# A change to a kernel

A Trainium2 kernel in Tile for eight cores. Each change is traced through the code before it is run; then its result is given, and at the end why.

## The inputs

From the reference program:

~~~python
kernel_name = 'mk_sandwich_d1_jaxref_r4_623ace'
~~~

The reference program's inputs, by name, type and shape, before any split over the cores:

~~~text
L0_attn_x: bfloat16 [2, 2048, 256]
L0_attn_ln1_g: bfloat16 [256]
L0_attn_ln1_b: bfloat16 [256]
L0_attn_ln2_g: bfloat16 [256]
L0_attn_ln2_b: bfloat16 [256]
L0_attn_time_decay: bfloat16 [256]
L0_attn_time_first: bfloat16 [256]
L0_attn_time_mix_k: bfloat16 [256]
L0_attn_time_mix_v: bfloat16 [256]
L0_attn_time_mix_r: bfloat16 [256]
L0_attn_att_Wk: bfloat16 [256, 256]
L0_attn_att_Wv: bfloat16 [256, 256]
L0_attn_att_Wr: bfloat16 [256, 256]
L0_attn_att_Wo: bfloat16 [256, 256]
L0_attn_cm_k: bfloat16 [256]
L0_attn_cm_r: bfloat16 [256]
L0_attn_ffn_Wk: bfloat16 [1024, 256]
L0_attn_ffn_Wr: bfloat16 [256, 256]
L0_attn_ffn_Wv: bfloat16 [256, 1024]
L0_ffn_ln1_g: bfloat16 [256]
L0_ffn_ln1_b: bfloat16 [256]
L0_ffn_ln2_g: bfloat16 [256]
L0_ffn_ln2_b: bfloat16 [256]
L0_ffn_Wq: bfloat16 [256, 256]
L0_ffn_Wk: bfloat16 [256, 256]
L0_ffn_Wv: bfloat16 [256, 256]
L0_ffn_Wo: bfloat16 [256, 256]
L0_ffn_Wg: bfloat16 [256, 8]
L0_ffn_W1: bfloat16 [8, 256, 1024]
L0_ffn_b1: bfloat16 [8, 1024]
L0_ffn_W2: bfloat16 [8, 1024, 256]
L0_ffn_b2: bfloat16 [8, 256]
~~~

## The kernel

This version passes the check below. Parts that the changes do not touch are left out, as marked.

~~~python
import contextlib
import math
import ml_dtypes
import numpy as np
from concourse import bass, mybir
F = mybir.dt.float32
HB = mybir.dt.bfloat16
FH = mybir.dt.float16
AF = mybir.ActivationFunctionType
ALU = mybir.AluOpType
AX = mybir.AxisListType
PSUM = bass.MemoryType.PSUM
EPS = 1e-5
GAMMA = 3.4
L_LO, L_HI = 1e-28, 1e30
NEG = -1e38
LS, LS_LN = 2.0 ** -40, -40 * math.log(2.0)
def input_shard_spec():
    return {}
def _tables():
    tab = np.zeros((8, 26), np.float32)
    for pid in range(8):
# ... lines 23 to 32 left out
def kernel(tc, ins, outs):
    nc = tc.nc
    out = outs[0]
    A = lambda n: ins["L0_attn_" + n]
    B = lambda n: ins["L0_ffn_" + n]
    ALL = [list(range(8))]
    V, S, G, T, SY = nc.vector, nc.scalar, nc.gpsimd, nc.tensor, nc.sync
# ... lines 40 to 51 left out
    with tc.tile_pool(name="cp", bufs=1) as cp, contextlib.ExitStack() as _stk:
        astk = contextlib.ExitStack()
        ap = astk.enter_context(tc.tile_pool(name="ap", bufs=1))
        xf = A("x")[:, :, :].rearrange("b t c -> (b t) c")
        def wload(name, src, eng, rows, pool=cp):
            t = pool.tile([128, rows // 128, src.shape[1]], HB, name=name)
            eng.dma_start(out=t[:], in_=src[:, :].rearrange("(n p) c -> p n c", p=128))
            return t
        identb = cp.tile([128, 128], HB, name="identb")
        S.dma_start(out=identb[:], in_=c_eyeb[:, :])
# ... lines 62 to 65 left out
        xo = cp.tile([128, 4, 256], HB, name="xo")
        xh = cp.tile([2, 256], HB, name="xh")
# ... lines 68 to 72 left out
        tab = cp.tile([128, 26], F, name="tab")
        perm = cp.tile([2, 2], HB, name="perm")
        SY.dma_start(out=perm[:], in_=c_perm[:, :])
        SY.dma_start(out=tab[:], in_=c_tab[bass.ds(pid, 1), :].to_broadcast([128, 26]))
        prow = cp.tile([7, 256], HB, name="prow")
        prow2 = cp.tile([8, 256], HB, name="prow2")
# ... lines 79 to 86 left out
        iota = ap.tile([128, 513], F, name="iota")
# ... lines 88 to 91 left out
        fv_r = wload("fv_r", A("ffn_Wv"), SY, 256, ap)
        ind8t = cp.tile([128, 32], HB, name="ind8t")
        SY.dma_start(out=ind8t[:], in_=c_ind8[:, :])
        floor = cp.tile([64, 1], F, name="floor")
# ... lines 96 to 98 left out
        wv = wload("wv", B("Wv"), SY, 256)
        wo = wload("wo", B("Wo"), SY, 256)
        wg = wload("wg", B("Wg"), SY, 256)
        b1r = cp.tile([64, 128], HB, name="b1r")
        SY.dma_start(out=b1r[:], in_=B("b1")[:, :].rearrange("e (n f) -> (e n) f", f=128))
        b2t = cp.tile([8, 256], HB, name="b2t")
        SY.dma_start(out=b2t[:], in_=B("b2")[:, :])
        y = cp.tile([128, 4, 256], F, name="y")
        z0 = cp.tile([128, 4, 256], F, name="z0")
        hmask, hneg = tab[:, 24:25], tab[:, 25:26]
        def bn(pool, src, n, P=128, tag=""):
            mv = pool.tile([P, n, 2], F, name="mv" + tag)
            for i in range(n):
                st = pool.tile([P, 6], F, name="st" + tag, bufs=4)
                V.bn_stats(st[:], src(i))
                V.bn_aggr(mv[:, i, :], st[:])
            return mv
        def rstd(pool, mv, n, scale, bias, P=128, tag=""):
            r = pool.tile([P, n], F, name="rs" + tag)
            S.activation(r[:], mv[:, :, 1], AF.Ln, scale=scale, bias=bcol(bias)[:P, :])
            S.activation(r[:], r[:], AF.Exp, scale=-0.5)
            return r
        bc = {}
        def bcol(v):
            if v not in bc:
                t = cp.tile([128, 1], F, name="bc%d" % len(bc))
                V.memset(t[:], v)
                bc[v] = t
            return bc[v]
# ... lines 128 to 134 left out
        onesb = cp.tile([128, 128], HB, name="onesb")
        V.memset(onesb[:], 1.0)
        Kt = cp.tile([128, 8, 512], FH, name="Kt")
        Qt = cp.tile([128, 8, 512], FH, name="Qt")
        wz = ap.tile([128, 512], HB, name="wz")
        V.memset(wz[:], 0.0)
        Va = cp.tile([128, 8, 4, 2, 32], FH, name="Va")
# ... lines 142 to 146 left out
        with astk, tc.tile_pool(name="aps", bufs=1, space=PSUM) as pp:
            def tp():
                return pp.tile([128, 2, 512], FH, name="tp", bufs=2)
            def mm():
                return pp.tile([128, 512], F, name="mm", bufs=4)
            identh = cp.tile([128, 128], FH, name="identh")
# ... lines 153 to 158 left out
            def parts(mvx, sx, n, P, tag):
                nm = ap.tile([P, n], F, name="nm" + tag)
                V.scalar_tensor_tensor(nm[:], mvx[:, :, 0], -1.0, sx[:], op0=ALU.mult, op1=ALU.mult)
                res = []
                for q, src in enumerate((sx, nm)):
                    hb = ap.tile([P, n], HB, name="hb%d%s" % (q, tag))
                    lo = ap.tile([P, n], F, name="lo%d%s" % (q, tag))
                    V.tensor_copy(hb[:], src[:])
                    V.tensor_sub(lo[:], src[:], hb[:])
                    res += [src, lo]
                return res
            pk = parts(mv, s2, 4, 128, "a")
            pkh = parts(mvh, s2h, 1, 2, "h")
            dg = ap.tile([128, 4, 4, 128], HB, name="dg")
# ... lines 173 to 175 left out
            dgh = ap.tile([2, 4, 2], HB, name="dgh")
            for q in range(4):
                V.tensor_scalar(dgh[:, q, :], perm[:], pkh[q][:, 0:1], None, op0=ALU.mult)
            ptp = pp.tile([128, 2, 16], HB, name="sm", bufs=1)
            for ct in range(2):
                T.transpose(ptp[:, ct, 0:7], prow[:, ct * 128:(ct + 1) * 128], identb[:7, :7])
            pT = cp.tile([128, 2, 16], F, name="pT")
            pT2 = cp.tile([128, 2, 8], F, name="pT2")
            V.tensor_copy(pT[:, :, 0:7], ptp[:, :, 0:7])
            par = lambda i, ct: pT[:, ct, i:i + 1] if i < 7 else pT2[:, ct, i - 7:i - 6]
            wdec = cp.tile([128, 2], F, name="wdec")
            S.activation(wdec[:], pT[:, :, 5], AF.Exp)
            V.tensor_scalar(wdec[:], wdec[:], -1.0, None, op0=ALU.mult)
            C1, C2 = 25.0, 55.0
            uc = cp.tile([128, 2], F, name="uc")
            V.tensor_scalar(uc[:], pT[:, :, 6], C1, None, op0=ALU.add)
            zps = [mm(), mm()]
            zph = pp.tile([128, 2, 2], F, name="sm", bufs=1)
            for ct in range(2):
                cs_ = slice(ct * 128, (ct + 1) * 128)
                for i in range(4):
                    for q in range(4):
                        T.matmul(zps[ct][:, i * 128:(i + 1) * 128], lhsT=xo[:, i, cs_] if q < 2 else onesb[:], rhs=dg[:, i, q, :],
                                 start=q == 0, stop=q == 3)
                for q in range(4):
                    T.matmul(zph[:, ct, :], lhsT=xh[:, cs_] if q < 2 else onesb[0:2, :], rhs=dgh[:, q, :], start=q == 0, stop=q == 3)
            iw = ap.tile([128, 2, 513], F, name="iw")
            for ot in range(2):
                S.activation(iw[:, ot], iota[:], AF.Copy, scale=wdec[:, ot:ot + 1])
            def wT(dst_fn, src, nrow, ncol):
                for ct in range(ncol):
                    for r0 in range(0, nrow, 4):
                        n = min(4, nrow - r0)
                        t = pp.tile([128, 512], HB, name="tw", bufs=2, tag="tp")
                        for r in range(n):
                            T.transpose(t[:, r * 128:(r + 1) * 128], src[:, r0 + r, ct * 128:(ct + 1) * 128], identb[:])
                        dst_fn(ct, r0 * 128, n * 128, t)
            wT3 = ap.tile([128, 3, 2, 256], HB, name="wT3")
            for j, wr_ in enumerate((wk_r, wv_r, wr_r)):
                wT(lambda ct, o, n, t, j=j: S.copy(wT3[:, j, ct, :], t[:, :256]), wr_, 2, 2)
            xaT = ap.tile([128, 2, 514], F, name="xaT")
            for ct in range(2):
                V.tensor_scalar(xaT[:, ct, 0:2], zph[:, ct, :], par(0, ct), par(1, ct), op0=ALU.mult, op1=ALU.add)
            V.tensor_scalar(xaT[:, :, 0:2], xaT[:, :, 0:2], hmask, None, op0=ALU.mult)
            S.activation(xaT[:, 0, 2:514], zps[0][:], AF.Identity, scale=par(0, 0), bias=par(1, 0))
            V.tensor_scalar(xaT[:, 1, 2:514], zps[1][:], par(0, 1), par(1, 1), op0=ALU.mult, op1=ALU.add)
            df = ap.tile([128, 2, 513], F, name="df")
            x32 = ap.tile([128, 2, 2, 513], F, name="x32")
            xhi = ap.tile([128, 3, 2, 513], FH, name="xhi")
            xlo = ap.tile([128, 2, 2, 513], FH, name="xlo")
# ... lines 226 to 232 left out
            kS = ap.tile([128, 2, 513], F, name="kS")
            vS = ap.tile([128, 2, 513], F, name="vS")
            er = ap.tile([128, 2, 513], F, name="er")
            psh = pp.tile([128, 6], F, name="sm", bufs=1)
# ... lines 237 to 260 left out
            wps = pp.tile([128, 512], F, name="wps", bufs=1)
            for _ in range(30):
                T.matmul(wps[:], lhsT=wz[:, 0:128], rhs=wz[:], start=True, stop=True)
            st = ap.tile([128, 3, 2, 513], F, name="st")
# ... lines 265 to 271 left out
            e1 = ap.tile([128, 2, 511], F, name="e1")
            e2 = ap.tile([128, 2, 511], F, name="e2")
            e2v = ap.tile([128, 2, 511], F, name="e2v")
# ... lines 275 to 285 left out
            sm = ap.tile([128, 3, 2], F, name="smr")
            V.tensor_copy(sm[:], st[:, :, :, 512])
            sall = ap.tile([128, 8, 3, 2], F, name="sall")
# ... lines 289 to 292 left out
            m1 = ap.tile([128, 2, 513], F, name="m1")
            E2 = ap.tile([128, 2, 513], F, name="E2")
# ... lines 295 to 306 left out
            cw = ap.tile([128, 2, 8], F, name="cw")
            for ot in range(2):
                V.scalar_tensor_tensor(cw[:, ot, :], tab[:, 0:8], wdec[:, ot:ot + 1], tab[:, 16:24], op0=ALU.mult, op1=ALU.add)
            pall = ap.tile([128, 2, 8], F, name="pall")
            V.tensor_add(pall[:], cw[:], sall[:, :, 2, :].rearrange("p r o -> p o r"))
            pm = ap.tile([128, 2], F, name="pm")
# ... lines 313 to 319 left out
            ab = ap.tile([128, 2, 2], F, name="ab")
            V.tensor_mul(pall[:], pall[:], tab[:, 8:16].unsqueeze(1).to_broadcast([128, 2, 8]))
            for s_ in range(2):
                abx = ap.tile([128, 2, 8], F, name="abx", bufs=2)
                V.tensor_mul(abx[:], pall[:], sall[:, :, s_, :].rearrange("p r o -> p o r"))
                V.reduce_sum(ab[:, s_, :], abx[:], axis=AX.X)
            rw = ap.tile([128, 2, 513], FH, name="rw")
            for ot in range(2):
                V.scalar_tensor_tensor(d1[:, ot], E[:, ot], ab[:, 1, ot:ot + 1], d1[:, ot], op0=ALU.mult, op1=ALU.add)
                S.activation(d1[:, ot], d1[:, ot], AF.Ln, scale=LS, bias=bcol(LS)[:, :])
                V.scalar_tensor_tensor(n1[:, ot], E[:, ot], ab[:, 0, ot:ot + 1], n1[:, ot], op0=ALU.mult, op1=ALU.add)
                V.tensor_add(d1[:, ot], d1[:, ot], er[:, ot])
                S.activation(d1[:, ot], d1[:, ot], AF.Exp, scale=-1.0, bias=bcol(LS_LN)[:, :])
                V.tensor_mul(rw[:, ot], n1[:, ot], d1[:, ot])
            ptp2 = pp.tile([128, 2, 8], HB, name="sm", bufs=1)
            for ct in range(2):
                T.transpose(ptp2[:, ct, :], prow2[:, ct * 128:(ct + 1) * 128], identb[:8, :8])
            V.tensor_copy(pT2[:], ptp2[:])
            V.tensor_copy(identh[:], identb[:])
            b1p = pp.tile([128, 64], HB, name="tw", bufs=2, tag="tp")
            T.transpose(b1p[:], b1r[:], identb[:64, :64])
            b1T = cp.tile([128, 64], F, name="b1T")
            V.tensor_copy(b1T[:], b1p[:])
            woT = ap.tile([128, 2, 256], HB, name="woT")
            wT(lambda ct, o, n, t: S.copy(woT[:, ct, o:o + n], t[:, :n]), wo_r, 2, 2)
            fkT = ap.tile([128, 2, 1024], HB, name="fkT")
            wT(lambda ct, o, n, t: S.mul(fkT[:, ct, o:o + n], t[:, :n], 0.0625), fk_r, 8, 2)
            frT = ap.tile([128, 2, 256], HB, name="frT")
            wT(lambda ct, o, n, t: S.copy(frT[:, ct, o:o + n], t[:, :n]), fr_r, 2, 2)
            fvT = ap.tile([128, 8, 256], HB, name="fvT")
            c256 = ap.tile([128, 1], F, name="c256")
            V.tensor_scalar(c256[:], ab[:, 0, 0:1], 0.0, 256.0, op0=ALU.mult, op1=ALU.add)
            wT(lambda ct, o, n, t: S.activation(fvT[:, ct, o:o + n], t[:, :n], AF.Copy, scale=c256[:, :]), fv_r, 2, 8)
            x0 = y
            x0h = ap.tile([2, 256], F, name="x0h")
            nm1 = ap.tile([128, 4], F, name="nm1")
            nm1h = ap.tile([2, 1], F, name="nm1h")
# ... lines 357 to 360 left out
            x0b = ap.tile([128, 2, 4, 256], FH, name="x0b")
            G.tensor_copy(x0b[:, 0], x0[:])
            G.tensor_sub(x0b[:, 1], x0[:], x0b[:, 0])
            G.tensor_scalar(x0h[:], xh[:], s1h[:], nm1h[:], op0=ALU.mult, op1=ALU.add)
            x1 = z0
            x1h = ap.tile([1, 256], F, name="x1h")
            psx = mm()
            for ot in range(2):
                T.matmul(psx[0:1, :256], lhsT=rw[:, ot, 0:1], rhs=woT[:, ot, :], start=ot == 0, stop=ot == 1)
            V.tensor_add(x1h[:], psx[0:1, :256], x0h[0:1, :])
            xps = []
            for i in range(4):
                ps = mm()
                for q in range(2):
                    T.matmul(ps[:, :256], lhsT=identh[:], rhs=x0b[:, q, i, :], start=q == 0, stop=False)
                for ot in range(2):
                    T.matmul(ps[:, :256], lhsT=rw[:, ot, 1 + i * 128:1 + (i + 1) * 128], rhs=woT[:, ot, :], start=False, stop=ot == 1)
                xps.append(ps)
            mv2h = bn(ap, lambda i: x1h[:, :], 1, P=1, tag="h")
            mv2 = bn(ap, lambda i: xps[i][:, :256], 4, tag="a")
            t2h = rstd(ap, mv2h, 1, 1.0, EPS, P=1, tag="h2")
            t2 = rstd(ap, mv2, 4, 1.0, EPS, tag="a2")
            nm2 = ap.tile([128, 4], F, name="nm2")
            V.scalar_tensor_tensor(nm2[:], mv2[:, :, 0], -1.0, t2[:], op0=ALU.mult, op1=ALU.mult)
            z2 = ap.tile([128, 4, 256], FH, name="zz")
            z2h = ap.tile([1, 256], FH, name="z2h")
            V.tensor_scalar(z2h[:], x1h[:], mv2h[:, 0, 0:1], t2h[:], op0=ALU.subtract, op1=ALU.mult)
            for i in range(4):
                if i % 2:
                    V.tensor_scalar(z2[:, i, :], xps[i][:, :256], t2[:, i:i + 1], nm2[:, i:i + 1], op0=ALU.mult, op1=ALU.add)
                else:
                    S.activation(z2[:, i, :], xps[i][:, :256], AF.Identity, scale=t2[:, i:i + 1], bias=nm2[:, i:i + 1])
            for i in range(4):
                S.copy(x1[:, i, :], xps[i][:, :256])
            xcT = ap.tile([128, 2, 513], FH, name="xcT")
            zt = tp()
            zth = pp.tile([128, 2, 2], FH, name="sm", bufs=1)
            for ct in range(2):
                T.transpose(zth[:, ct, 0:1], z2h[:, ct * 128:(ct + 1) * 128], identh[0:1, 0:1])
                for i in range(4):
                    T.transpose(zt[:, ct, i * 128:(i + 1) * 128], z2[:, i, ct * 128:(ct + 1) * 128], identh[:])
            for ct in range(2):
                V.tensor_scalar(xcT[:, ct, 0:1], zth[:, ct, 0:1], par(7, ct), par(8, ct), op0=ALU.mult, op1=ALU.add)
                if ct:
                    V.tensor_scalar(xcT[:, ct, 1:513], zt[:, ct, :], par(7, ct), par(8, ct), op0=ALU.mult, op1=ALU.add)
                else:
                    S.activation(xcT[:, ct, 1:513], zt[:, ct, :], AF.Identity, scale=par(7, ct), bias=par(8, ct))
            V.tensor_scalar(xcT[:, :, 0:1], xcT[:, :, 0:1], hmask, None, op0=ALU.mult)
            df2 = ap.tile([128, 2, 512], FH, name="df2")
            xk2 = ap.tile([128, 2, 512], FH, name="xk2")
            xr2 = ap.tile([128, 2, 512], FH, name="xr2")
            xr32 = iw[:, :, 0:512]
            for ct in range(2):
                V.tensor_sub(df2[:, ct], xcT[:, ct, 1:513], xcT[:, ct, 0:512])
                V.scalar_tensor_tensor(xk2[:, ct], df2[:, ct], par(9, ct), xcT[:, ct, 0:512], op0=ALU.mult, op1=ALU.add)
            for ct in range(2):
                G.tensor_scalar(xr32[:, ct], df2[:, ct], par(10, ct), 0.0, op0=ALU.mult, op1=ALU.add)
                G.tensor_add(xr2[:, ct], xr32[:, ct], xcT[:, ct, 0:512])
            kk = ap.tile([128, 8, 512], FH, name="kk")
            for h in range(8):
                ps = mm()
                for ct in range(2):
                    T.matmul(ps[:], lhsT=fkT[:, ct, h * 128:(h + 1) * 128], rhs=xk2[:, ct, :], start=ct == 0, stop=ct == 1)
                rl = ap.tile([128, 512], F, name="rl", bufs=3)
                S.activation(rl[:], ps[:], AF.Relu)
                if h % 2:
                    S.activation(kk[:, h, :], rl[:], AF.Square)
                else:
                    V.tensor_mul(kk[:, h, :], rl[:], ps[:])
            sg = ap.tile([128, 4, 256], F, name="sg")
            for i in range(4):
                ps = mm()
                for ct in range(2):
                    T.matmul(ps[:, :256], lhsT=xr2[:, ct, i * 128:(i + 1) * 128], rhs=frT[:, ct, :], start=ct == 0, stop=ct == 1)
                V.tensor_scalar(sg[:, i, :], ps[:, :256], -40.0, None, op0=ALU.max)
                S.activation(sg[:, i, :], sg[:, i, :], AF.Exp, scale=-1.0)
                S.activation(sg[:, i, :], sg[:, i, :], AF.Ln, bias=bcol(1.0)[:, :])
                S.activation(sg[:, i, :], sg[:, i, :], AF.Exp, scale=-1.0)
            x2 = x32[:].rearrange("p a b c -> p (a b c)")[:, 0:1024].rearrange("p (i c) -> p i c", i=4)
            for i in range(4):
                ps = mm()
                for h in range(8):
                    T.matmul(ps[:, :256], lhsT=kk[:, h, i * 128:(i + 1) * 128], rhs=fvT[:, h, :], start=h == 0, stop=h == 7)
                V.tensor_mul(x2[:, i, :], ps[:, :256], sg[:, i, :])
                V.tensor_add(x2[:, i, :], x2[:, i, :], x1[:, i, :])
            def rsm(mvx, i, scale, bias, tag):
                r = ap.tile([128, 2, 2], F, name="rm" + tag, bufs=2)
                S.activation(r[:, 0], mvx[:, i:i + 2, 1], AF.Ln, scale=scale, bias=bcol(bias)[:, :])
                S.activation(r[:, 0], r[:, 0], AF.Exp, scale=-0.5)
                V.scalar_tensor_tensor(r[:, 1], mvx[:, i:i + 2, 0], -1.0, r[:, 0], op0=ALU.mult, op1=ALU.mult)
                return r
            z4 = ap.tile([128, 4, 256], FH, name="zz")
            mv3 = ap.tile([128, 4, 2], F, name="mv3")
            mv4 = ap.tile([128, 4, 2], F, name="mv4")
            zt = tp()
            for i in range(0, 4, 2):
                for k in (i, i + 1):
                    bst = ap.tile([128, 6], F, name="bst", bufs=4)
                    V.bn_stats(bst[:], x2[:, k, :])
                    V.bn_aggr(mv3[:, k, :], bst[:])
                r = rsm(mv3, i, 1.0, EPS, "3")
                for k in (i, i + 1):
                    S.activation(x2[:, k, :], x2[:, k, :], AF.Identity, scale=r[:, 0, k - i:k - i + 1], bias=r[:, 1, k - i:k - i + 1])
                    V.tensor_add(y[:, k, :], x2[:, k, :], xo[:, k, :])
                    bst = ap.tile([128, 6], F, name="bst", bufs=4)
                    V.bn_stats(bst[:], y[:, k, :])
                    V.bn_aggr(mv4[:, k, :], bst[:])
                r = rsm(mv4, i, 1 + EPS, E1, "4")
                for k in (i, i + 1):
                    S.activation(z4[:, k, :], y[:, k, :], AF.Identity, scale=r[:, 0, k - i:k - i + 1], bias=r[:, 1, k - i:k - i + 1])
                for k in (i, i + 1):
                    for ct in range(2):
                        T.transpose(zt[:, ct, k * 128:(k + 1) * 128], z4[:, k, ct * 128:(ct + 1) * 128], identh[:])
                if i == 0:
                    for _ in range(10):
                        T.matmul(wps[:], lhsT=identh[:], rhs=z4[:, 0:2, :], start=True, stop=True)
                r = rsm(mv4, i, 1.0, EPS, "5")
                for k in (i, i + 1):
                    G.tensor_scalar(z0[:, k, :], y[:, k, :], r[:, 0, k - i:k - i + 1], r[:, 1, k - i:k - i + 1], op0=ALU.mult, op1=ALU.add)
            wkg = ap.tile([128, 2, 256], FH, name="wkg")
            for ct in range(2):
                G.tensor_scalar(wkg[:, ct, :], wk[:, ct, :], par(11, ct), 0.0, op0=ALU.mult, op1=ALU.add)
            zT = ap.tile([128, 2, 512], FH, name="zT")
            hT = ap.tile([128, 2, 512], FH, name="hT")
            for ct in range(2):
                S.copy(zT[:, ct, :], zt[:, ct, :])
                V.tensor_scalar(hT[:, ct, :], zt[:, ct, :], par(11, ct), par(12, ct), op0=ALU.mult, op1=ALU.add)
            ks = ap.tile([128, 2, 512], FH, name="ks")
            qs = ap.tile([128, 2, 512], FH, name="qs")
            sqk = ap.tile([128, 2, 512], HB, name="sqk")
            sqq = ap.tile([128, 2, 512], HB, name="sqq")
            vs = ap.tile([128, 8, 4, 32], FH, name="vs")
            sak = ap.tile([128, 2], F, name="sak")
            sakb = ap.tile([128, 2], HB, name="sakb")
            for hl in range(2):
                ps = mm()
                for ct in range(2):
                    T.matmul(ps[:], lhsT=wkg[:, ct, hl * 128:(hl + 1) * 128], rhs=zT[:, ct, :], start=ct == 0, stop=ct == 1)
                V.tensor_copy(ks[:, hl, :], ps[:])
                S.activation(sqk[:, hl, :], ps[:], AF.Square, accum_out=sak[:, hl:hl + 1])
            for hl in range(2):
                ps = mm()
                for ct in range(2):
                    T.matmul(ps[:], lhsT=wq[:, ct, hl * 128:(hl + 1) * 128], rhs=hT[:, ct, :], start=ct == 0, stop=ct == 1)
                V.tensor_scalar(qs[:, hl, :], ps[:], 0.25, None, op0=ALU.mult)
                S.activation(sqq[:, hl, :], ps[:], AF.Square, scale=0.25)
            for i in range(4):
                ps = mm()
                for ct in range(2):
                    T.matmul(ps[:, :256], lhsT=hT[:, ct, i * 128:(i + 1) * 128], rhs=wv[:, ct, :], start=ct == 0, stop=ct == 1)
                src = ps[:, :256].rearrange("p (h s d) -> p s h d", h=2, s=8)
                V.tensor_copy(vs[:, :, i, :].rearrange("p s (h d) -> p s h d", h=2), src)
            nk = ap.tile([64, 1], F, name="nk")
            cs = ap.tile([64, 512], F, name="cs")
            csh = ap.tile([64, 512], FH, name="csh")
            V.tensor_copy(sakb[:], sak[:])
            psn = pp.tile([128, 2], F, name="sm", bufs=1)
            ps = mm()
            for hl in range(2):
                o = slice(32 * hl, 32 * hl + 32)
                T.matmul(psn[o, 0:1], lhsT=ind8t[:], rhs=sakb[:, hl:hl + 1], start=True, stop=True)
            V.tensor_scalar(nk[:], psn[0:64, 0:1], GAMMA * GAMMA / (512.0 * 16.0), None, op0=ALU.mult)
            for hl in range(2):
                o = slice(32 * hl, 32 * hl + 32)
                T.matmul(ps[o, :], lhsT=ind8t[:], rhs=sqq[:, hl, :], start=True, stop=True)
            S.activation(cs[:], ps[0:64, :], AF.Ln, scale=nk[:], bias=bcol(1e-12)[0:64, :])
            S.activation(csh[:], cs[:], AF.Exp, scale=0.5)
            Vr = cp.tile([128, 8, 4, 32], FH, name="Vr")
            with tc.collective(replica_groups=ALL, shared_outs=[Kt[:], Qt[:], Vr[:]], sems=3) as cc:
                def send(dst, row, n, src, sem):
                    for hl in range(2):
                        for base in (0, 64):
                            o = base + 32 * hl + row
                            cc.remote_dma_broadcast_einops(dst[o:o + n], src[:, hl, :], remote_sem=cc.sems[sem],
                                                           rearrange="R (S d) t -> S d R t", sizes=dict(d=n))
                send(Kt, 0, 16, ks, 0)
                send(Qt, 0, 16, qs, 1)
                for hl in range(2):
                    for base in (0, 64):
                        o = base + 32 * hl + 16
                        cc.remote_dma_broadcast_einops(Qt[o:o + 1], csh[32 * hl:32 * hl + 8], remote_sem=cc.sems[1],
                                                       rearrange="R (S d) t -> S d R t", sizes=dict(d=1))
                cc.remote_dma_broadcast_einops(Vr[:], vs[:], remote_sem=cc.sems[2], rearrange="R p S i c -> S p R i c")
                cc.wait_inc(cc.sems[0], 64, acquire=[Kt[:]])
                cc.wait_inc(cc.sems[1], 128, acquire=[Qt[:]])
                cc.wait_inc(cc.sems[2], 16, acquire=[Vr[:]])
        wp = _stk.enter_context(tc.tile_pool(name="wp", bufs=1))
        w1 = wp.tile([128, 8, 2, 1024], HB, name="w1")
        w2 = wp.tile([128, 8, 8, 256], HB, name="w2")
# ... lines 550 to 553 left out
        onesh = wp.tile([128, 1], FH, name="onesh")
        V.memset(onesh[:], 1.0)
        of = out[:, :, :].rearrange("b t c -> (b t) c")
        def attend(bp, good):
            pools = []
            def ms(dt=F):
                return pools[-1].tile([128, 512], dt, name="ms" if dt == F else "mh", bufs=2 if len(pools) == 1 else 8, tag="ms")
            def warm():
                for _ in range(2 if len(pools) == 1 else 0):
                    T.matmul(ms()[:], lhsT=w1[:, 0, 0, 0:128], rhs=w1[:, 0, 0, 0:512], start=True, stop=True)
            def rsq(mv, tag):
                v = bp.tile([128, 3], F, name="rv" + tag, bufs=2)
                iy = bp.tile([128, 1], mybir.dt.int32, name="ri" + tag, bufs=2)
# ... lines 567 to 570 left out
                r = bp.tile([128, 1], F, name="rr" + tag, bufs=2)
# ... lines 572 to 577 left out
            class Q:
                def __init__(q, rd, acc):
                    q.rd, q.last, q.yp = rd, rd == 3, {}
                    ac = bp.tile([64, 8, 128], F, name="ac", bufs=2)
# ... lines 582 to 584 left out
                    q.cl = cl = bp.tile([128, 2, 2, 128], F, name="cl", bufs=2)
# ... lines 586 to 592 left out
                def norm(q):
                    rc = bp.tile([128, 2, 128], F, name="rc", bufs=2)
                    V.reciprocal(rc[:], q.cl[:, 1])
                    q.cn = bp.tile([128, 2, 128], FH, name="cn", bufs=2)
                    V.tensor_mul(q.cn[:], q.cl[:, 0], rc[:])
                def proj(q):
                    q.xb = bp.tile([128, 256], F, name="xb", bufs=2)
                    ps = ms()
                    for hl in range(2):
                        T.matmul(ps[:, :256], lhsT=q.cn[:, hl, :], rhs=wo[:, hl, :], start=hl == 0, stop=hl == 1)
                    V.tensor_add(q.xb[:], ps[:, :256], z0[:, q.rd, :])
                    mv = bn(bp, lambda i: q.xb[:], 1, tag="e")
                    t6 = rsq(mv, "e")
                    q.z5 = bp.tile([128, 256], FH, name="z5", bufs=2)
                    V.tensor_scalar(q.z5[:], q.xb[:], mv[:, 0, 0:1], t6[:], op0=ALU.subtract, op1=ALU.mult)
                def tr(q):
                    zt = ms(FH)
                    q.xt = bp.tile([128, 2, 128], FH, name="xt", bufs=2)
                    for ct in range(2):
                        T.transpose(zt[:, ct * 128:(ct + 1) * 128], q.z5[:, ct * 128:(ct + 1) * 128], identh[:])
                    if q.last:
                        qs_[2].down_add(0)
                    for ct in range(2):
                        V.tensor_scalar(q.xt[:, ct, :], zt[:, ct * 128:(ct + 1) * 128], par(13, ct), par(14, ct), op0=ALU.mult, op1=ALU.add)
                    q.hp = bp.tile([128, 64, 128], FH, name="hp", bufs=2)
                    q.h1 = q.hp
                def route(q):
# ... lines 620 to 622 left out
                    q.lgs = bp.tile([128, 8], F, name="lgs", bufs=2)
                    q.srt = bp.tile([128, 8], F, name="srt", bufs=2)
                    q.wt = bp.tile([128, 8], F, name="wt", bufs=2)
                    hs = bp.tile([128, 1], F, name="hs", bufs=2)
# ... lines 627 to 631 left out
                def weights(q):
                    S.activation(q.wt[:], q.wt[:], AF.Tanh)
                    V.tensor_scalar(q.wt[:], q.wt[:], 0.5, 0.5, op0=ALU.mult, op1=ALU.add)
                    V.scalar_tensor_tensor(q.wt[:], q.lgs[:], q.srt[:, 1:2], q.wt[:], op0=ALU.is_ge, op1=ALU.mult)
                    q.wth = bp.tile([128, 8], FH, name="wth", bufs=2)
                    V.tensor_copy(q.wth[:], q.wt[:])
                def up(q, f4, direct=False):
# ... lines 639 to 651 left out
                    if f4 == 6 and good is not None:
                        gd = bp.tile([128, 2, 128], F, name="gd", bufs=2)
                        V.tensor_scalar(gd[:], q.cl[:, 1], L_LO, None, op0=ALU.is_gt)
                        V.scalar_tensor_tensor(gd[:], q.cl[:, 1], L_HI, gd[:], op0=ALU.is_le, op1=ALU.mult, accum_out=good[:, q.rd:q.rd + 1])
                def bias_w(q):
                    wtT = ms(FH)
                    T.transpose(wtT[0:8, 0:128], q.wth[:], identh[:])
                    q.wts = bp.tile([8, 128], FH, name="wts", bufs=2)
                    V.tensor_copy(q.wts[:], wtT[0:8, 0:128])
                def bias(q):
                    yp = ms()
                    T.matmul(yp[:, :256], lhsT=q.wts[:], rhs=b2t[:], start=True, stop=True)
                    V.tensor_add(q.xb[:], yp[:, :256], q.xb[:])
                def gelu(q, o, n):
                    S.activation(q.h1[:, o:o + n, :], q.hp[:, o:o + n, :], AF.Gelu_apprx_tanh)
                def down_mm(q, e):
                    q.yp[e] = ms()
                    for f in range(8):
                        T.matmul(q.yp[e][:, :256], lhsT=q.h1[:, 8 * e + f, :], rhs=w2[:, e, f, :], start=f == 0, stop=f == 7)
                def down_add(q, e):
                    V.scalar_tensor_tensor(q.xb[:], q.yp.pop(e)[:, :256], q.wt[:, e:e + 1], q.xb[:], op0=ALU.mult, op1=ALU.add)
                def down(q, e):
                    q.down_mm(e)
                    q.down_add(e)
                def fin(q):
                    mv = bn(bp, lambda i: q.xb[:], 1, tag="f")
                    t7 = rstd(bp, mv, 1, 1.0, EPS, tag="f") if q.last else rsq(mv, "f")
                    ob = bp.tile([128, 256], HB, name="ob", bufs=2)
                    V.tensor_scalar(q.xb[:], q.xb[:], mv[:, 0, 0:1], t7[:], op0=ALU.subtract, op1=ALU.mult)
                    V.tensor_add(ob[:], q.xb[:], y[:, q.rd, :])
                    oall = bp.tile([128, 8, 256], HB, name="oall", bufs=2)
# ... lines 683 to 726 left out
            def busy(n):
                for _ in range(n):
                    T.matmul(ms()[:, :256], lhsT=w1[:, 0, 0, 0:128], rhs=w1[:, 0, 0, 0:256], start=True, stop=True)
            def tail():
# ... lines 731 to 767 left out
                if good is not None:
                    gh = bp.tile([128, 32], FH, name="gh")
                    V.tensor_copy(gh[:], goods[:].rearrange("p r s -> p (r s)"))
                while dn:
                    if len(dn) == 2 and good is not None:
                        gp = ms()
                        T.matmul(gp[0:1, 0:32], lhsT=onesh[:], rhs=gh[:], start=True, stop=True)
                        gs = bp.tile([1, 1], F, name="gs")
# ... lines 776 to 786 left out
            def av(upto):
                while len(pend) >= 4 and pend[3][0] < upto:
                    for _, (rd, kt, b, hl), p in [pend.pop(0) for _ in range(4)]:
                        if (kt, b, hl) == (0, 0, 0):
                            accs[rd] = pp.tile([128, 512], F, name="acc", bufs=1)
                        j = 32 * (2 * b + hl)
                        T.matmul(accs[rd][j:j + 32, :], lhsT=Va[:, 4 * b + kt // 4, kt % 4, hl, :], rhs=p,
                                 start=kt == 0, stop=kt == 15)
                    if kt == 15:
                        t_ = post(rd, accs[rd])
                        bg.append([next(t_, None), t_])
            order_ = {mybir.EngineType.PE, mybir.EngineType.Activation}
            with tc.manual_schedule(engines=order_), contextlib.ExitStack() as pstk:
                pp = pstk.enter_context(tc.tile_pool(name="tps", bufs=1, space=PSUM))
                pools.append(pp)
                tc.keep_in_program_order(S.preload_act_table_set("exp_and_others"))
                for n, g in enumerate(groups):
                    nb = 2 if n % 2 else 3
                    sp = pp.tile([128, nb, 512], F, name="spB" if n % 2 else "spA", bufs=1)
# ... lines 806 to 815 left out
                    pt = bp.tile([128, 3, 512], HB, name="pt", bufs=5)
# ... lines 817 to 825 left out
                pools.append(pstk.enter_context(tc.tile_pool(name="eps", bufs=1, space=PSUM)))
                with tc.manual_schedule(engines={mybir.EngineType.DVE}):
                    tail()
        good = wp.tile([128, 4], F, name="good")
        goods = wp.tile([128, 8, 4], F, name="goods")
        flag = wp.tile([1, 1], mybir.dt.int32, name="flag")
        with tc.tile_pool(name="tp", bufs=1) as bp:
            attend(bp, good)
        bad = nc.values_load(flag[0:1, 0:1], min_val=0, max_val=1)
        with tc.If(bad != 0):
            with tc.tile_pool(name="fb", bufs=1) as fb, tc.tile_pool(name="fbs", bufs=1, space=PSUM) as fp:
                mx = fb.tile([128, 4, 16], F, name="mx")
                for c in range(4):
                    b, j = c // 2, 32 * c
                    for qt in range(16):
                        sc = fp.tile([128, 4, 512], F, name="sc", bufs=1)
# ... lines 842 to 845 left out
                mh = fb.tile([128, 64], FH, name="mh")
                V.tensor_copy(mh[:], mx[:].rearrange("p c q -> p (c q)"))
                mp = fp.tile([64, 128], FH, name="mp", bufs=1)
                T.transpose(mp[:], mh[:], identh[:])
                mt = fb.tile([64, 128], FH, name="mt")
# ... lines 851 to 853 left out
            with tc.tile_pool(name="tp2", bufs=1) as bp:
                attend(bp, None)
~~~

## The check

Each version is built for the chip and then run in the instruction-level simulator with its race detector on. The run must end, and the outputs must be finite and agree with the reference within bounds. A version can fail by a data race, a semaphore race, a deadlock, NaN or inf, wrong values, a read of memory that it has not written, or a refusal by the build. The simulator fills memory that was never written with NaN and refuses most reads of bytes that still belong to an earlier tile. Tile gives a tile its slot at its first write; tiles of one tag take their slots in the order in which the code first writes them, while other ready work may be reordered; a deadlock over slots is found when the kernel is built.

## Change 1, to the kernel above

~~~diff
--- before.py
+++ after.py
@@ -204,9 +204,9 @@
                 S.activation(iw[:, ot], iota[:], AF.Copy, scale=wdec[:, ot:ot + 1])
             def wT(dst_fn, src, nrow, ncol):
                 for ct in range(ncol):
-                    for r0 in range(0, nrow, 4):
-                        n = min(4, nrow - r0)
-                        t = pp.tile([128, 512], HB, name="tw", bufs=2, tag="tp")
+                    for r0 in range(0, nrow, 8):
+                        n = min(8, nrow - r0)
+                        t = pp.tile([128, 1024], HB, name="tw", bufs=2, tag="tp")
                         for r in range(n):
                             T.transpose(t[:, r * 128:(r + 1) * 128], src[:, r0 + r, ct * 128:(ct + 1) * 128], identb[:])
                         dst_fn(ct, r0 * 128, n * 128, t)
@@ -336,6 +336,12 @@
                 T.transpose(ptp2[:, ct, :], prow2[:, ct * 128:(ct + 1) * 128], identb[:8, :8])
             V.tensor_copy(pT2[:], ptp2[:])
             V.tensor_copy(identh[:], identb[:])
+            cf = ap.tile([128, 4, 2, 2], F, name="cf")
+            for m in range(2):
+                V.tensor_mul(cf[:, 0, m], pT2[:, :, 2 + m], pT2[:, :, 0])
+                V.tensor_sub(cf[:, 1, m], pT2[:, :, 0], cf[:, 0, m])
+                V.tensor_scalar(cf[:, 2, m], pT2[:, :, 2 + m], -1.0, 1.0, op0=ALU.mult, op1=ALU.add)
+                V.tensor_mul(cf[:, 3, m], pT2[:, :, 2 + m], pT2[:, :, 1])
             b1p = pp.tile([128, 64], HB, name="tw", bufs=2, tag="tp")
             T.transpose(b1p[:], b1r[:], identb[:64, :64])
             b1T = cp.tile([128, 64], F, name="b1T")
@@ -347,9 +353,13 @@
             frT = ap.tile([128, 2, 256], HB, name="frT")
             wT(lambda ct, o, n, t: S.copy(frT[:, ct, o:o + n], t[:, :n]), fr_r, 2, 2)
             fvT = ap.tile([128, 8, 256], HB, name="fvT")
-            c256 = ap.tile([128, 1], F, name="c256")
-            V.tensor_scalar(c256[:], ab[:, 0, 0:1], 0.0, 256.0, op0=ALU.mult, op1=ALU.add)
-            wT(lambda ct, o, n, t: S.activation(fvT[:, ct, o:o + n], t[:, :n], AF.Copy, scale=c256[:, :]), fv_r, 2, 8)
+            for c0 in range(0, 8, 4):
+                t = pp.tile([128, 4, 256], HB, name="tv", bufs=1, tag="wps")
+                for ct in range(4):
+                    for r in range(2):
+                        T.transpose(t[:, ct, r * 128:(r + 1) * 128], fv_r[:, r, (c0 + ct) * 128:(c0 + ct + 1) * 128], identb[:])
+                S.mul(fvT[:, c0:c0 + 4, :], t[:], 256.0)
+            wps = pp.tile([128, 512], F, name="wps", bufs=1)
             x0 = y
             x0h = ap.tile([2, 256], F, name="x0h")
             nm1 = ap.tile([128, 4], F, name="nm1")
@@ -376,104 +386,110 @@
                 for ot in range(2):
                     T.matmul(ps[:, :256], lhsT=rw[:, ot, 1 + i * 128:1 + (i + 1) * 128], rhs=woT[:, ot, :], start=False, stop=ot == 1)
                 xps.append(ps)
-            mv2h = bn(ap, lambda i: x1h[:, :], 1, P=1, tag="h")
-            mv2 = bn(ap, lambda i: xps[i][:, :256], 4, tag="a")
-            t2h = rstd(ap, mv2h, 1, 1.0, EPS, P=1, tag="h2")
-            t2 = rstd(ap, mv2, 4, 1.0, EPS, tag="a2")
-            nm2 = ap.tile([128, 4], F, name="nm2")
-            V.scalar_tensor_tensor(nm2[:], mv2[:, :, 0], -1.0, t2[:], op0=ALU.mult, op1=ALU.mult)
-            z2 = ap.tile([128, 4, 256], FH, name="zz")
-            z2h = ap.tile([1, 256], FH, name="z2h")
-            V.tensor_scalar(z2h[:], x1h[:], mv2h[:, 0, 0:1], t2h[:], op0=ALU.subtract, op1=ALU.mult)
-            for i in range(4):
-                if i % 2:
-                    V.tensor_scalar(z2[:, i, :], xps[i][:, :256], t2[:, i:i + 1], nm2[:, i:i + 1], op0=ALU.mult, op1=ALU.add)
-                else:
-                    S.activation(z2[:, i, :], xps[i][:, :256], AF.Identity, scale=t2[:, i:i + 1], bias=nm2[:, i:i + 1])
-            for i in range(4):
-                S.copy(x1[:, i, :], xps[i][:, :256])
-            xcT = ap.tile([128, 2, 513], FH, name="xcT")
-            zt = tp()
-            zth = pp.tile([128, 2, 2], FH, name="sm", bufs=1)
-            for ct in range(2):
-                T.transpose(zth[:, ct, 0:1], z2h[:, ct * 128:(ct + 1) * 128], identh[0:1, 0:1])
-                for i in range(4):
-                    T.transpose(zt[:, ct, i * 128:(i + 1) * 128], z2[:, i, ct * 128:(ct + 1) * 128], identh[:])
-            for ct in range(2):
-                V.tensor_scalar(xcT[:, ct, 0:1], zth[:, ct, 0:1], par(7, ct), par(8, ct), op0=ALU.mult, op1=ALU.add)
-                if ct:
-                    V.tensor_scalar(xcT[:, ct, 1:513], zt[:, ct, :], par(7, ct), par(8, ct), op0=ALU.mult, op1=ALU.add)
-                else:
-                    S.activation(xcT[:, ct, 1:513], zt[:, ct, :], AF.Identity, scale=par(7, ct), bias=par(8, ct))
-            V.tensor_scalar(xcT[:, :, 0:1], xcT[:, :, 0:1], hmask, None, op0=ALU.mult)
-            df2 = ap.tile([128, 2, 512], FH, name="df2")
-            xk2 = ap.tile([128, 2, 512], FH, name="xk2")
-            xr2 = ap.tile([128, 2, 512], FH, name="xr2")
-            xr32 = iw[:, :, 0:512]
-            for ct in range(2):
-                V.tensor_sub(df2[:, ct], xcT[:, ct, 1:513], xcT[:, ct, 0:512])
-                V.scalar_tensor_tensor(xk2[:, ct], df2[:, ct], par(9, ct), xcT[:, ct, 0:512], op0=ALU.mult, op1=ALU.add)
-            for ct in range(2):
-                G.tensor_scalar(xr32[:, ct], df2[:, ct], par(10, ct), 0.0, op0=ALU.mult, op1=ALU.add)
-                G.tensor_add(xr2[:, ct], xr32[:, ct], xcT[:, ct, 0:512])
-            kk = ap.tile([128, 8, 512], FH, name="kk")
-            for h in range(8):
-                ps = mm()
-                for ct in range(2):
-                    T.matmul(ps[:], lhsT=fkT[:, ct, h * 128:(h + 1) * 128], rhs=xk2[:, ct, :], start=ct == 0, stop=ct == 1)
-                rl = ap.tile([128, 512], F, name="rl", bufs=3)
-                S.activation(rl[:], ps[:], AF.Relu)
-                if h % 2:
-                    S.activation(kk[:, h, :], rl[:], AF.Square)
-                else:
-                    V.tensor_mul(kk[:, h, :], rl[:], ps[:])
-            sg = ap.tile([128, 4, 256], F, name="sg")
-            for i in range(4):
-                ps = mm()
-                for ct in range(2):
-                    T.matmul(ps[:, :256], lhsT=xr2[:, ct, i * 128:(i + 1) * 128], rhs=frT[:, ct, :], start=ct == 0, stop=ct == 1)
-                V.tensor_scalar(sg[:, i, :], ps[:, :256], -40.0, None, op0=ALU.max)
-                S.activation(sg[:, i, :], sg[:, i, :], AF.Exp, scale=-1.0)
-                S.activation(sg[:, i, :], sg[:, i, :], AF.Ln, bias=bcol(1.0)[:, :])
-                S.activation(sg[:, i, :], sg[:, i, :], AF.Exp, scale=-1.0)
-            x2 = x32[:].rearrange("p a b c -> p (a b c)")[:, 0:1024].rearrange("p (i c) -> p i c", i=4)
-            for i in range(4):
-                ps = mm()
-                for h in range(8):
-                    T.matmul(ps[:, :256], lhsT=kk[:, h, i * 128:(i + 1) * 128], rhs=fvT[:, h, :], start=h == 0, stop=h == 7)
-                V.tensor_mul(x2[:, i, :], ps[:, :256], sg[:, i, :])
-                V.tensor_add(x2[:, i, :], x2[:, i, :], x1[:, i, :])
             def rsm(mvx, i, scale, bias, tag):
                 r = ap.tile([128, 2, 2], F, name="rm" + tag, bufs=2)
                 S.activation(r[:, 0], mvx[:, i:i + 2, 1], AF.Ln, scale=scale, bias=bcol(bias)[:, :])
                 S.activation(r[:, 0], r[:, 0], AF.Exp, scale=-0.5)
                 V.scalar_tensor_tensor(r[:, 1], mvx[:, i:i + 2, 0], -1.0, r[:, 0], op0=ALU.mult, op1=ALU.mult)
                 return r
+            mv2h = bn(ap, lambda i: x1h[:, :], 1, P=1, tag="h")
+            t2h = rstd(ap, mv2h, 1, 1.0, EPS, P=1, tag="h2")
+            z2 = ap.tile([128, 4, 256], FH, name="zz")
+            z2h = ap.tile([1, 256], FH, name="z2h")
+            mv2 = ap.tile([128, 4, 2], F, name="mv2")
+            V.tensor_scalar(z2h[:], x1h[:], mv2h[:, 0, 0:1], t2h[:], op0=ALU.subtract, op1=ALU.mult)
+            def stats(dst, src):
+                bst = ap.tile([128, 6], F, name="bst", bufs=4)
+                V.bn_stats(bst[:], src)
+                V.bn_aggr(dst, bst[:])
+            zts = [tp()[:, 0, :], tp()[:, 0, :]]
+            zth = pp.tile([128, 2, 2], FH, name="sm", bufs=1)
+            for i in range(0, 4, 2):
+                for k in (i, i + 1):
+                    stats(mv2[:, k, :], xps[k][:, :256])
+                r = rsm(mv2, i, 1.0, EPS, "2")
+                S.activation(z2[:, i, :], xps[i][:, :256], AF.Identity, scale=r[:, 0, 0:1], bias=r[:, 1, 0:1])
+                V.tensor_scalar(z2[:, i + 1, :], xps[i + 1][:, :256], r[:, 0, 1:2], r[:, 1, 1:2], op0=ALU.mult, op1=ALU.add)
+                for k in (i, i + 1):
+                    for ct in range(2):
+                        T.transpose(zts[ct][:, k * 128:(k + 1) * 128], z2[:, k, ct * 128:(ct + 1) * 128], identh[:])
+                if i == 0:
+                    for ct in range(2):
+                        T.transpose(zth[:, ct, 0:1], z2h[:, ct * 128:(ct + 1) * 128], identh[0:1, 0:1])
+                    for _ in range(6):
+                        T.matmul(wps[:], lhsT=identh[:], rhs=z2[:, 0:2, :], start=True, stop=True)
+            xch = ap.tile([128, 2], F, name="xch")
+            mixb = ap.tile([128, 2, 2, 512], FH, name="mixb")
+            mixed = ap.tile([128, 2, 2, 512], FH, name="mixed")
+            for ct in range(2):
+                V.tensor_scalar(xch[:, ct:ct + 1], zth[:, ct, 0:1], par(7, ct), par(8, ct), op0=ALU.mult, op1=ALU.add)
+            V.tensor_scalar(xch[:], xch[:], hmask, None, op0=ALU.mult)
+            for m in range(2):
+                for ct in range(2):
+                    V.tensor_scalar(mixb[:, m, ct, 0:1], xch[:, ct:ct + 1], cf[:, 2, m, ct:ct + 1], cf[:, 3, m, ct:ct + 1],
+                                    op0=ALU.mult, op1=ALU.add)
+                    S.activation(mixb[:, m, ct, 1:512], zts[ct][:, 0:511], AF.Identity, scale=cf[:, 1, m, ct:ct + 1], bias=par(8, ct))
+                    V.scalar_tensor_tensor(mixed[:, m, ct], zts[ct], cf[:, 0, m, ct:ct + 1], mixb[:, m, ct], op0=ALU.mult, op1=ALU.add)
+            xk2, xr2 = mixed[:, 0], mixed[:, 1]
+            for i in range(4):
+                S.copy(x1[:, i, :], xps[i][:, :256])
+            for _ in range(6):
+                T.matmul(wps[:], lhsT=identh[:], rhs=mixb[:, 0, 1, :], start=True, stop=True)
+            kk = ap.tile([128, 8, 512], FH, name="kk")
+            for h in range(8):
+                ps = mm()
+                for ct in range(2):
+                    T.matmul(ps[:], lhsT=fkT[:, ct, h * 128:(h + 1) * 128], rhs=xk2[:, ct, :], start=ct == 0, stop=ct == 1)
+                if h in (1, 3, 6):
+                    rl = ap.tile([128, 512], F, name="rl", bufs=3)
+                    S.activation(rl[:], ps[:], AF.Relu)
+                    S.activation(kk[:, h, :], rl[:], AF.Square)
+                else:
+                    V.scalar_tensor_tensor(kk[:, h, :], ps[:], 0.0, ps[:], op0=ALU.max, op1=ALU.mult)
+            sg = ap.tile([128, 4, 256], F, name="sg")
+            for i in range(0, 4, 2):
+                ps = mm()
+                for k in (i, i + 1):
+                    for ct in range(2):
+                        T.matmul(ps[:, (k - i) * 256:(k - i + 1) * 256], lhsT=xr2[:, ct, k * 128:(k + 1) * 128], rhs=frT[:, ct, :], start=ct == 0, stop=ct == 1)
+                sp = sg[:, i:i + 2, :]
+                V.tensor_scalar(sp, ps[:].rearrange("p (k c) -> p k c", k=2), -40.0, None, op0=ALU.max)
+                S.activation(sp, sp, AF.Exp, scale=-1.0)
+                S.activation(sp, sp, AF.Ln, bias=bcol(1.0)[:, :])
+                S.activation(sp, sp, AF.Exp, scale=-1.0)
+            x2 = x32[:].rearrange("p a b c -> p (a b c)")[:, 0:1024].rearrange("p (i c) -> p i c", i=4)
             z4 = ap.tile([128, 4, 256], FH, name="zz")
             mv3 = ap.tile([128, 4, 2], F, name="mv3")
             mv4 = ap.tile([128, 4, 2], F, name="mv4")
-            zt = tp()
-            for i in range(0, 4, 2):
+            zts = [tp()[:, 0, :], tp()[:, 0, :]]
+            def y1(i):
                 for k in (i, i + 1):
-                    bst = ap.tile([128, 6], F, name="bst", bufs=4)
-                    V.bn_stats(bst[:], x2[:, k, :])
-                    V.bn_aggr(mv3[:, k, :], bst[:])
+                    ps = mm()
+                    for h in range(8):
+                        T.matmul(ps[:, :256], lhsT=kk[:, h, k * 128:(k + 1) * 128], rhs=fvT[:, h, :], start=h == 0, stop=h == 7)
+                    V.tensor_mul(x2[:, k, :], ps[:, :256], sg[:, k, :])
+                    V.tensor_add(x2[:, k, :], x2[:, k, :], x1[:, k, :])
+                    stats(mv3[:, k, :], x2[:, k, :])
                 r = rsm(mv3, i, 1.0, EPS, "3")
                 for k in (i, i + 1):
                     S.activation(x2[:, k, :], x2[:, k, :], AF.Identity, scale=r[:, 0, k - i:k - i + 1], bias=r[:, 1, k - i:k - i + 1])
+            def y2(i):
+                for k in (i, i + 1):
                     V.tensor_add(y[:, k, :], x2[:, k, :], xo[:, k, :])
-                    bst = ap.tile([128, 6], F, name="bst", bufs=4)
-                    V.bn_stats(bst[:], y[:, k, :])
-                    V.bn_aggr(mv4[:, k, :], bst[:])
+                    stats(mv4[:, k, :], y[:, k, :])
                 r = rsm(mv4, i, 1 + EPS, E1, "4")
                 for k in (i, i + 1):
                     S.activation(z4[:, k, :], y[:, k, :], AF.Identity, scale=r[:, 0, k - i:k - i + 1], bias=r[:, 1, k - i:k - i + 1])
                 for k in (i, i + 1):
                     for ct in range(2):
-                        T.transpose(zt[:, ct, k * 128:(k + 1) * 128], z4[:, k, ct * 128:(ct + 1) * 128], identh[:])
-                if i == 0:
-                    for _ in range(10):
-                        T.matmul(wps[:], lhsT=identh[:], rhs=z4[:, 0:2, :], start=True, stop=True)
+                        T.transpose(zts[ct][:, k * 128:(k + 1) * 128], z4[:, k, ct * 128:(ct + 1) * 128], identh[:])
+            y1(0)
+            y1(2)
+            y2(0)
+            for _ in range(8):
+                T.matmul(wps[:], lhsT=identh[:], rhs=z4[:, 0:2, :], start=True, stop=True)
+            y2(2)
+            for i in range(0, 4, 2):
                 r = rsm(mv4, i, 1.0, EPS, "5")
                 for k in (i, i + 1):
                     G.tensor_scalar(z0[:, k, :], y[:, k, :], r[:, 0, k - i:k - i + 1], r[:, 1, k - i:k - i + 1], op0=ALU.mult, op1=ALU.add)
@@ -483,8 +499,8 @@
             zT = ap.tile([128, 2, 512], FH, name="zT")
             hT = ap.tile([128, 2, 512], FH, name="hT")
             for ct in range(2):
-                S.copy(zT[:, ct, :], zt[:, ct, :])
-                V.tensor_scalar(hT[:, ct, :], zt[:, ct, :], par(11, ct), par(12, ct), op0=ALU.mult, op1=ALU.add)
+                S.copy(zT[:, ct, :], zts[ct])
+                V.tensor_scalar(hT[:, 1 - ct, :], zts[1 - ct], par(11, 1 - ct), par(12, 1 - ct), op0=ALU.mult, op1=ALU.add)
             ks = ap.tile([128, 2, 512], FH, name="ks")
             qs = ap.tile([128, 2, 512], FH, name="qs")
             sqk = ap.tile([128, 2, 512], HB, name="sqk")
@@ -497,19 +513,13 @@
                 for ct in range(2):
                     T.matmul(ps[:], lhsT=wkg[:, ct, hl * 128:(hl + 1) * 128], rhs=zT[:, ct, :], start=ct == 0, stop=ct == 1)
                 V.tensor_copy(ks[:, hl, :], ps[:])
-                S.activation(sqk[:, hl, :], ps[:], AF.Square, accum_out=sak[:, hl:hl + 1])
+                S.activation(sqk[:, hl, :], ks[:, hl, :], AF.Square, accum_out=sak[:, hl:hl + 1])
             for hl in range(2):
                 ps = mm()
                 for ct in range(2):
                     T.matmul(ps[:], lhsT=wq[:, ct, hl * 128:(hl + 1) * 128], rhs=hT[:, ct, :], start=ct == 0, stop=ct == 1)
                 V.tensor_scalar(qs[:, hl, :], ps[:], 0.25, None, op0=ALU.mult)
-                S.activation(sqq[:, hl, :], ps[:], AF.Square, scale=0.25)
-            for i in range(4):
-                ps = mm()
-                for ct in range(2):
-                    T.matmul(ps[:, :256], lhsT=hT[:, ct, i * 128:(i + 1) * 128], rhs=wv[:, ct, :], start=ct == 0, stop=ct == 1)
-                src = ps[:, :256].rearrange("p (h s d) -> p s h d", h=2, s=8)
-                V.tensor_copy(vs[:, :, i, :].rearrange("p s (h d) -> p s h d", h=2), src)
+                S.activation(sqq[:, hl, :], qs[:, hl, :], AF.Square)
             nk = ap.tile([64, 1], F, name="nk")
             cs = ap.tile([64, 512], F, name="cs")
             csh = ap.tile([64, 512], FH, name="csh")
@@ -525,6 +535,12 @@
                 T.matmul(ps[o, :], lhsT=ind8t[:], rhs=sqq[:, hl, :], start=True, stop=True)
             S.activation(cs[:], ps[0:64, :], AF.Ln, scale=nk[:], bias=bcol(1e-12)[0:64, :])
             S.activation(csh[:], cs[:], AF.Exp, scale=0.5)
+            for i in range(4):
+                ps = mm()
+                for ct in range(2):
+                    T.matmul(ps[:, :256], lhsT=hT[:, ct, i * 128:(i + 1) * 128], rhs=wv[:, ct, :], start=ct == 0, stop=ct == 1)
+                src = ps[:, :256].rearrange("p (h s d) -> p s h d", h=2, s=8)
+                V.tensor_copy(vs[:, :, i, :].rearrange("p s (h d) -> p s h d", h=2), src)
             Vr = cp.tile([128, 8, 4, 32], FH, name="Vr")
             with tc.collective(replica_groups=ALL, shared_outs=[Kt[:], Qt[:], Vr[:]], sems=3) as cc:
                 def send(dst, row, n, src, sem):
~~~

### Trace

1. The diff, in order:
   - `wT`: eight rows per trip, `t` [128, 1024] HB, tag `tp`.
   - `cf` [128,4,2,2] F, built from `pT2`.
   - `fvT`: `tv` tiles [128,4,256] HB under tag `wps`, scale 256.0 immediate, then a second `wps` tile; `c256` goes.
   - Norm and transpose: `rsm` moves up, `stats` is new, two `tp()` tiles in `zts`, `zth` in `sm`, six warm matmuls.
   - `mixb`/`mixed` replace `xcT`, `df2`, `xk2`, `xr2`, `xr32`.
   - `x1` copies move later.
   - `kk`: new `scalar_tensor_tensor` for five heads.
   - `sg`: two groups per `mm` bank.
   - `y1`/`y2` split, with `zts` rebound.
   - `zT`/`hT` order; `sqk` from `ks`, `sqq` from `qs`; the `vs` block moves after `csh`.

2. PSUM size. `tp` [128,2,512] FH is 2048 bytes, and the new `t` is 1024 x 2 = 2048. `tv` is 4 x 256 x 2 = 2048, equal to `wps` at 512 x 4. Banks: `tp` 2, `mm` 4, `sm` 1, `wps` 1, so 8 of 8, unchanged.

3. `wT` trips. `fk_r`, nrow 8: r0 = 0, n = 8, and r = 0, 3, 7 write columns 0, 384, 896; `S.mul(fkT[:, ct, 0:1024], t[:, :1024])` reads exactly what was written. With nrow 2, n = 2 and `t[:, :256]` is written. Closed by the ranges.

4. `tv`. c0 = 0, ct = 0, r = 1 transposes `fv_r[:, 1, 0:128]` into `t[:, 0, 128:256]`; c0 = 4, ct = 3 uses columns 896:1024. `S.mul(fvT[:, c0:c0 + 4, :], t[:], 256.0)` gives the old layout, and `c256` was 0*ab + 256. Does slot order on `wps` form a cycle? The order is the 30 warm matmuls, tv0, tv1, then the new `wps`. Each predecessor's last accessor is a PE matmul or an `S.mul` that depends only on `fv_r` and `identb`. No cycle.

5. `cf` algebra. With g = `pT2` index 0, b = index 1, mu = index 2+m: cf0 = mu g, cf1 = g - mu g, cf2 = 1 - mu, cf3 = mu b. The old value mu*x_t + (1-mu)*x_{t-1} expands to cf0 z_t + cf1 z_{t-1} + b. That is `mixb[:, m, ct, 1:512]` from `zts[ct][:, 0:511]` with bias `par(8, ct)`, plus the cf0 term. Column 0 is cf2*xch + cf3, with `xch` masked before use. m = 0 and 1 match old `par(9)` and `par(10)`. `V.tensor_copy(pT2[:], ptp2[:])` precedes the `cf` lines. Values agree.

6. Is every byte of `zts` and `mixb` written before use? k = 0..3 fills `zts[ct]` columns 0:512. V writes column 0 of `mixb` and S writes 1:512 before the full read in `mixed`. The warm matmul after i == 0 reads `z2[:, 0:2, :]`, written by S for k = 0 and by V for k = 1. `mixb[:, 0, 1, :]` is complete before its six matmuls. The `mixed` operands are one PSUM tensor (`zts[ct]`) and one SBUF tensor (`mixb`), with an fp32 pointer scalar.

7. `mm` slots. `psx` and four `xps` make five tiles over four slots; `psx` ends at `V.tensor_add(x1h...)`, so `xps[3]` can start. The `xps` tiles live until `S.copy(x1...)`, now after `mixed`. Do those copies wait on a `kk` matmul? They read only `xps`, and the ACT work ahead of them needs `zts` and `cf`, none of it behind `kk`. No deadlock.

8. `kk` for h = 0: `V.scalar_tensor_tensor(kk[:, h, :], ps[:], 0.0, ps[:], op0=ALU.max, op1=ALU.mult)`. `ps = mm()` is a PSUM tile, so in0 and in1 are both PSUM tensors. The removed form was `V.tensor_mul(kk[:, h, :], rl[:], ps[:])`, with `rl` in SBUF. The Trainium skill's PSUM page states that a VectorE instruction may take at most one tensor input from PSUM, and that with two the chip reads the second as zeros without an error. The exceptions are pointer scalars and the match-value pairs; neither covers this line, since both operands are full 512-column tensors. Does using the same tile twice help? The rule counts inputs, not tiles. This occurs for h = 0, 2, 4, 5, 7; h = 1, 3, 6 keep the legal ACT path. The operand pair breaks a hardware rule on every schedule.

9. What follows if it is not refused? With in1 as zeros, `kk` is max(ps,0)*0 = 0 in five of eight heads, so `x2` loses most of its FFN term: finite but wrong. If the pair is evaluated arithmetically, max(ps,0)*ps equals the old relu squared and the values agree. The printed lines do not decide which.

10. `sg`: k = i fills columns 0:256 and stops, then k = i+1 starts on 256:512 of the same bank. The second start clears the bits of that bank but not the data, and the first group is already complete, so nothing is lost. `ps` viewed as [128,2,256] matches `sp`.

11. `y1`/`y2`. `y1(0)` and `y1(2)` fill `x2`, `mv3`; `y2(0)` writes `z4[:, 0:2]` before the eight warm matmuls read it. `zts` is rebound before `y2` runs, so the closure sees the second pair, whose slots free once `mixed` has read the first. `z4` shares tag `zz` with `z2`, whose last readers are the earlier transposes and warm matmuls. The closing `rsm(mv4...)` loop reads all four columns after both `y2` calls.

12. Tail. `hT[:, 1 - ct]` covers ct = 1 then 0, so both halves exist. `sqk` reads `ks` in SBUF, and `qs` already holds 0.25*ps, so its square matches. `cs` reads `ps` before the moved `vs` loop rebinds it, and `vs` is complete before the broadcast. SBUF: `mixb` and `mixed` add 8192 bytes; `xcT`, `df2`, `xk2`, `xr2` removed 2052 + 3 x 2048 = 8196, so growth is small. E1's line is left out.

13. Weighing. Everything but step 8 closes. Step 8 is an operand combination outside the hardware rule and is met on every schedule, at build before any run. A refusal for an illegal operand is the likeliest first failure; wrong values from zeroed heads come next; a pass remains possible if neither the build nor the simulator enforces the rule.

Verdict before the run: the build refuses it (chance of passing: 36 in 100).

### Result

The version was refused by the build.

~~~text
AssertionError: scalar_tensor_tensor: in0 and in1 cannot both be in PSUM; an instruction reads at most one non-scalar input from PSUM (copy one to SBUF first)
~~~

## Trying a fix

Step 8 found this fault: the message's in0 and in1 are both `ps[:]`, an `mm` tile in PSUM, for heads 0, 2, 4, 5 and 7. One operand has to come from SBUF; letting VectorE fill `rl` keeps those heads off ScalarE, as the change intended.

~~~diff
--- before.py
+++ after.py
@@ -441,10 +441,11 @@
                 for ct in range(2):
                     T.matmul(ps[:], lhsT=fkT[:, ct, h * 128:(h + 1) * 128], rhs=xk2[:, ct, :], start=ct == 0, stop=ct == 1)
+                rl = ap.tile([128, 512], F, name="rl", bufs=3)
                 if h in (1, 3, 6):
-                    rl = ap.tile([128, 512], F, name="rl", bufs=3)
                     S.activation(rl[:], ps[:], AF.Relu)
                     S.activation(kk[:, h, :], rl[:], AF.Square)
                 else:
-                    V.scalar_tensor_tensor(kk[:, h, :], ps[:], 0.0, ps[:], op0=ALU.max, op1=ALU.mult)
+                    V.tensor_scalar(rl[:], ps[:], 0.0, None, op0=ALU.max)
+                    V.tensor_mul(kk[:, h, :], rl[:], ps[:])
             sg = ap.tile([128, 4, 256], F, name="sg")
             for i in range(0, 4, 2):
~~~

Each of the five heads now multiplies `rl` from SBUF by `ps` from PSUM, so the product is relu squared as before. The `rl` tag keeps its three slots of 2048 bytes, each freed by its own head's product or square, so no space is added and no cycle arises. The other printed two-tensor VectorE lines have at most one PSUM input. A fault that the refusal hid, in the shared `wps` and `tp` slots or in rounding, remains the risk. Chance of passing: 87 in 100.

The patched version passed the check.

The pass confirms that the pair of PSUM operands was the only fault the check met. The other hunks passed together, so none is proven alone, and the patched version was not run on a chip. The patch cures the fault. It gives up the fused form: five heads now take two VectorE instructions, and all eight share the three `rl` slots. `S.activation(rl[:], ps[:], AF.Relu)` for some heads would also do.

## Why change 1 failed

The deciding rule is that a VectorE instruction takes at most one tensor input from PSUM; it stands on the Trainium skill's PSUM page, and the builder enforces it. It counts inputs, not tiles, and an immediate does not count. Before the change, the relu written to SBUF by ScalarE gave `V.tensor_mul(kk[:, h, :], rl[:], ps[:])` one input from each memory.

On a chip. The build refuses this version, so no program exists and nothing reaches a chip.

The trace in hindsight. Step 8 decided it and holds: it applied the limit to the tile given twice and listed the five heads correctly. Step 9 left open whether an unrefused pair reads zeros or is evaluated, and step 13 whether the limit is enforced; the refusal settles that the builder enforces it, so the "a pass remains possible" of step 13 is closed. The wrong-values branch in step 9 concerns an unchecked build and is not reached. The sum in step 12 holds: 8192 bytes added by `mixb` and `mixed` against 8196 removed. No second fault was named, and the patched version keeps the other hunks and passes. Step 12 noted that the line defining `E1` is left out.

To carry over. When a VectorE operation is fused so that it reads a matmul result directly, check the memory of each tensor input: at most one may be in PSUM, and the same PSUM tile given twice counts as two.
